# A change to a kernel

A Trainium2 kernel in raw Bass. Each change is traced through the code before it is run; then its result is given, and at the end why.

## The inputs

From the reference program:

~~~python
kernel_name = 'mk_adaln_d2_jaxref_r8_f7acf5'
~~~

The reference program's inputs, by name, type and shape:

~~~text
L0_attn_x: float32 [2, 1024, 256]
L0_attn_Wq: float32 [256, 256]
L0_attn_bq: float32 [256]
L0_attn_Wk: float32 [256, 256]
L0_attn_bk: float32 [256]
L0_attn_Wv: float32 [256, 256]
L0_attn_bv: float32 [256]
L0_ffn_gate_w: float32 [64, 256]
L0_ffn_gu_w: float32 [64, 128, 256]
L0_ffn_dp_w: float32 [64, 256, 64]
L0_ffn_sh_gate_w: float32 [64, 256]
L0_ffn_sh_up_w: float32 [64, 256]
L0_ffn_sh_down_w: float32 [256, 64]
L0_ffn_sh_gate1_w: float32 [1, 256]
L0_c: float32 [2, 256]
L0_wmod: float32 [256, 1536]
L1_attn_W_query: float32 [256, 256]
L1_attn_W_key: float32 [256, 256]
L1_attn_W_value: float32 [256, 256]
L1_attn_W_out: float32 [256, 256]
L1_attn_b_out: float32 [256]
L1_ffn_W_q: float32 [256, 128]
L1_ffn_keys: float32 [2, 64, 64]
L1_ffn_down_embed: float32 [512, 256]
L1_ffn_up_embed: float32 [512, 256]
L1_ffn_gate_w: float32 [256, 1024]
L1_ffn_up_w: float32 [256, 1024]
L1_ffn_down_w: float32 [1024, 256]
L1_c: float32 [2, 256]
L1_wmod: float32 [256, 1536]
~~~

## The kernel

This version passes the check below. Parts that the changes do not touch are left out, as marked.

~~~python
from contextlib import ExitStack
import concourse.bass as bass
from concourse import mybir
F32 = mybir.dt.float32
F32R = mybir.dt.float32r
BF16 = mybir.dt.bfloat16
U32 = mybir.dt.uint32
ALU = mybir.AluOpType
ACT = mybir.ActivationFunctionType
AX = mybir.AxisListType
P = 128
BATCH, SEQ, D = 2, 1024, 256
T = BATCH * SEQ
NT = T // P
TB = SEQ // P
KC = D // P
GW = 512
NG = T // GW
GB = SEQ // GW
# ... lines 20 to 22 left out
HEADS, HD = 16, 16
# ... lines 24 to 28 left out
HQ = 4
MASKED = -1.0e30
REPLACED = -3.0e38
# ... lines 32 to 35 left out
    shape = list(v.shape)
    shape[axis] = n
# ... lines 38 to 44 left out
def build(nc, a):
# ... lines 46 to 54 left out
    def sb(stack, name, shape, dt=F32):
        return stack.enter_context(nc.sbuf_tensor(name, shape, dt))
    with ctx:
        wt_dram = nc.dram_tensor("router_weights_t", (2 * PAIRS0, T), F32, kind="Internal").ap()
        qk_dram = nc.dram_tensor("qk_parts", (2, 3, BATCH * D, SEQ), BF16, kind="Internal").ap()
        ps = ctx.enter_context(nc.psum_tensor("ps", [P, 8, GW], F32))
# ... lines 61 to 77 left out
        ident_b = cbf[:, 0:P]
        mask_s = cbf[:, P:2 * P]
# ... lines 80 to 88 left out
        def ln_stats(g, link):
# ... lines 90 to 95 left out
            nc.vector.tensor_scalar(veps[:, 4 * g:4 * g + 4], mv[:, 4 * g:4 * g + 4, 1], EPS, None,
                                    ALU.add).then_inc(s_var, 1)
# ... lines 98 to 103 left out
        def ln_transposes(g, bank):
            for c in range(KC):
                for j in range(4):
                    last = nc.tensor.transpose(ps[:, bank + c, j * P:(j + 1) * P],
                                               xn[:, 4 * g + j, c * P:(c + 1) * P], ident)
            return last
        def ln_modulate(layer, shift, scale, g, bank):
            for c in range(KC):
                last = nc.scalar.activation(h_t[:, c, g * GW:(g + 1) * GW], ps[:, bank + c, :], ACT.Identity,
# ... lines 113 to 115 left out
        def high_h(layer, shift, scale, g, bank):
            for c in range(KC):
                last = nc.scalar.activation(h_hi[:, c, g * GW:(g + 1) * GW], ps[:, bank + c, :], ACT.Identity,
# ... lines 119 to 138 left out
        def guard(g, tmp, link):
# ... lines 140 to 142 left out
            link(nc.vector.scalar_tensor_tensor(g, tmp[0], -1.0, tmp[1], ALU.add, ALU.mult))
        def mod_finish(layer, link, src, parts):
            for part in parts:
# ... lines 146 to 148 left out
                last = nc.vector.tensor_scalar(m[:, 2:4, :], m[:, 2:4, :], 1.0, None, ALU.add)
            return last
        kept = len(held)
        with ExitStack() as st:
# ... lines 153 to 164 left out
            probs = sb(st, "probs", [P, 3, SEQ])
            probs_t = sb(st, "probs_t", [P, 2, SEQ])
# ... lines 167 to 180 left out
            with nc.Block() as block:
# ... lines 182 to 225 left out
                def _(dve):
# ... lines 227 to 243 left out
                    for g in range(NG):
# ... lines 245 to 249 left out
                        for m in range(KC):
                            dve.wait_ge(s_proj, 6 * g + 2 + m + 1)
                            nc.vector.tensor_scalar(kt[:, m, g * GW:(g + 1) * GW], ps[:, 4 + m, :],
                                                    bqk[:, 1, m:m + 1], None, ALU.add).then_inc(s_pev_d, 1)
# ... lines 254 to 325 left out
            s_sc, s_mx, s_exp, s_pt, s_ptd, s_pta, s_av, s_out = [sem(n) for n in
# ... lines 327 to 329 left out
            with nc.Block() as block:
# ... lines 331 to 334 left out
                def _(pe):
                    def scores(t):
# ... lines 337 to 340 left out
                        for lo in range(0, n, GW):
                            w = min(GW, n - lo)
                            out = ps[:, 2 * (t % 2) + lo // GW, 0:w]
                            diag = lo + w == n
                            for k in range(KC):
                                last = nc.tensor.matmul(out, qt[:, k, t * P:(t + 1) * P],
                                                        kt[:, k, b * SEQ + lo:b * SEQ + lo + w],
                                                        start=k == 0, stop=k == KC - 1 and not diag)
                            if diag:
                                last = nc.tensor.matmul(out[:, w - P:w], ident_b, mask_s, start=False, stop=True)
# ... lines 351 to 388 left out
                def _(act):
                    for t in range(NT + 1):
                        if t < NT:
                            n = (t % TB + 1) * P
                            act.wait_ge(s_mx, t + 1)
                            if t >= 3:
                                act.wait_ge(s_pt, pt_count(t - 2) - 1)
                            nc.scalar.activation(probs[:, t % 3, 0:n],
                                                 ps[:, 2 * (t % 2):2 * (t % 2) + 2, :].rearrange("p a n -> p (a n)")[:, 0:n],
                                                 ACT.Exp, bias=nmx[:, t:t + 1], scale=D ** -0.5,
                                                 accum_out=zs[:, t:t + 1]).then_inc(s_exp, 1)
# ... lines 400 to 407 left out
                def _(dve):
                    link = chain("b_dve", dve)
                    def output(u):
                        dve.wait_ge(s_av, u + 1)
                        link(nc.vector.scalar_tensor_tensor(att[:, u % 2, :], ps[:, 6 + u % 2, 0:D],
                                                            rz[:, u:u + 1], bv[:, :], ALU.mult, ALU.add))
                        link(nc.vector.tensor_tensor(att2[:, u % 2, :], att[:, u % 2, :], ga[:, u // TB, :], ALU.mult))
                        nc.vector.tensor_tensor(x_tok[:, u, :], x_tok[:, u, :], att2[:, u % 2, :],
                                                ALU.add).then_inc(s_out, 1)
                    for t in range(NT + 1):
                        if t < NT:
                            n = (t % TB + 1) * P
                            dve.wait_ge(s_sc, t + 1)
                            link(nc.vector.reduce_max(
                                mx[:, t:t + 1],
                                ps[:, 2 * (t % 2):2 * (t % 2) + 2, :].rearrange("p a n -> p (a n)")[:, 0:n], AX.X))
                            nc.vector.tensor_scalar(nmx[:, t:t + 1], mx[:, t:t + 1], -(D ** -0.5), None,
                                                    ALU.mult).then_inc(s_mx, 1)
# ... lines 426 to 440 left out
        wqkv1 = sb(ctx, "wqkv1", [P, 3, KC, D])
        rzb0 = sb(ctx, "rzb0", [P, KC, SEQ])
# ... lines 443 to 445 left out
        with ExitStack() as st:
# ... lines 447 to 459 left out
            with nc.Block() as block:
                @block.sync
                def _(sp):
# ... lines 463 to 465 left out
                    for n, w in enumerate(("wq1", "wk1", "wv1")):
                        sp.dma_start(wqkv1[:, n], a[w].rearrange("(k p) n -> p k n", p=P)).then_inc(s_w1, 16)
# ... lines 468 to 471 left out
                def _(act):
# ... lines 473 to 485 left out
                    for g in range(NG):
# ... lines 487 to 492 left out
                        if g == 0:
                            act.wait_ge(s_w1, 48)
                            nc.scalar.copy(wq1_hi[:, :, :, :], wqkv1[:, :, :, :]).then_inc(s_w1hi, 1)
# ... lines 496 to 503 left out
                def _(dve):
                    link = chain("c_dve", dve)
                    def choose(g):
# ... lines 507 to 513 left out
                        for t in range(4 * g, 4 * g + 4):
                            last = nc.vector.match_replace(lrep[:, t, :], top[:, t, :], lg[:, t, 0:E0], REPLACED)
                        link(last)
                        link(nc.vector.tensor_tensor(sel[:, ts, :], lrep[:, ts, :], lg[:, ts, 0:E0], ALU.not_equal))
                    def weigh(g):
                        ts = slice(4 * g, 4 * g + 4)
                        dve.wait_ge(s_exd, g + 1)
                        nc.vector.tensor_scalar(esg[:, ts], esg[:, ts], 1.0, None, ALU.add)
                        link(nc.vector.tensor_tensor(ex[:, ts, :], ex[:, ts, :], sel[:, ts, :], ALU.mult))
                        link(nc.vector.tensor_reduce(zsum[:, ts], ex[:, ts, :], AX.X, ALU.add))
# ... lines 524 to 543 left out
                def _(pool):
# ... lines 545 to 550 left out
                    nc.gpsimd.tensor_tensor(wq1_lo[:, :, :, :], wqkv1[:, :, :, :], wq1_hi[:, :, :, :].bitcast(F32),
# ... lines 552 to 585 left out
        def ffn(tag, layer, pairs, w_ap, weighted, raw_in, side=None):
            with ExitStack() as st:
# ... lines 588 to 592 left out
                wbc = sb(st, f"{tag}_wbc", [P, 3, SEQ]) if weighted else None
# ... lines 594 to 598 left out
                out_t = sb(st, f"{tag}_out", [P, KC, SEQ])
                wb_in = [S(f"wb{i}") for i in range(3)]
                s_whi, s_wlo, s_gu, s_silu, s_t, s_int, s_ihi, s_ilo, s_dn, s_acc, s_tr, s_add = [S(n) for n in
                    ("whi", "wlo", "gu", "silu", "t", "int", "ihi", "ilo", "dn", "acc", "tr", "add")]
# ... lines 603 to 613 left out
                with nc.Block() as block:
                    @block.sync
                    def _(sp):
                        def load(b, q, slot):
# ... lines 618 to 625 left out
                            if weighted:
# ... lines 627 to 633 left out
                                for e in range(2):
                                    row = wt_dram[bass.ds(rows_at[e], 1), b * SEQ:(b + 1) * SEQ]
                                    sp.dma_start(wbc[e * (P // 2):(e + 1) * (P // 2), slot, :],
                                                 row.to_broadcast([P // 2, SEQ])).then_inc(wb_in[slot], 16)
# ... lines 638 to 646 left out
                    def _(pe):
                        def gate_up(b, u, s):
                            slot, g = s // 2, s % 2
                            cols = slice(b * SEQ + g * GW, b * SEQ + (g + 1) * GW)
# ... lines 651 to 765 left out
                    def _(dve):
# ... lines 767 to 778 left out
                        def add_back(b):
                            for t in range(TB):
                                dve.wait_ge(s_tr, b * TB + t + 1)
                                nc.vector.tensor_tensor(x_tok[:, b * TB + t, :], ps[:, 4 + t % 4, 0:D],
                                                        x_tok[:, b * TB + t, :], ALU.add).then_inc(s_add, 1)
# ... lines 784 to 842 left out
        KR = 6 * HD
        KM = KR + 3
# ... lines 845 to 854 left out
        with ExitStack() as vst:
            vs = sb(vst, "v_ones", [P, NU, TB, 2 * HD])
            qk = sb(vst, "qk", [P, 2, 2 * HQ, SEQ], BF16)
            qk_t = h_t[:, :, :].bitcast(BF16).rearrange("p k (s h n) -> p (k s) h n", s=1, h=HQ)
            qs = [qk[:, 0, 0:HQ, :], qk[:, 0, HQ:, :], qk_t[:, 0]]
            ks = [qk[:, 1, 0:HQ, :], qk[:, 1, HQ:, :], qk_t[:, 1]]
            mparts = sb(vst, "mparts", [P, 3 * HQ * TB], BF16)
            mrow = sb(vst, "mrow", [3 * HQ * TB, P], BF16)
            parts = sb(vst, "parts", [P, 4, 3, GW], BF16)
            part1, part2, part3 = [parts[:, :, n, :] for n in range(3)]
            qk_in = [sem(f"f_qk{i}") for i in range(3)]
            s_sts = [sem(f"e_st{i}") for i in range(4)]
            def load_qk(sp, v):
                slot = v % 3
                rows = qk_dram.rearrange("w n (u d) t -> w n d u t", d=HD)
                for r, n in ((0, 3), (3, 2), (5, 1)):
                    for i in range(n):
# ... lines 872 to 874 left out
                        sp.dma_start(ks[slot][at, :, :],
                                     rows[1, 3 - n, :, v * HQ:(v + 1) * HQ, :]).then_inc(qk_in[slot], 16)
            with ExitStack() as st:
# ... lines 878 to 885 left out
                with nc.Block() as block:
                    @block.sync
                    def _(sp):
                        for j in range(NJ):
                            g, w, m = j // 4, (j // 2) % 2, j % 2
                            b, col = g // GB, (g % GB) * GW
                            if j == 8:
                                for i in range(4):
                                    sp.wait_ge(s_sts[i], 16 * 2)
# ... lines 895 to 898 left out
                            sp.dma_start(qk_dram[w, :, b * D + m * P:b * D + (m + 1) * P, col:col + GW]
                                         .rearrange("n p c -> p n c"), parts[:, j % 4]).then_inc(s_sts[j % 4], 16)
                    @block.scalar
                    def _(act):
# ... lines 903 to 910 left out
                        for g in range(NG):
                            if g + 1 < NG:
                                modulate(g + 1)
                            for j in range(4 * g, 4 * g + 4):
                                act.wait_ge(s_proj, 6 * g + j % 4 + 1)
                                if j >= 4:
                                    act.wait_ge(s_sts[j % 4], 16 * (j // 4))
# ... lines 918 to 925 left out
                    def _(dve):
# ... lines 927 to 932 left out
                        nc.vector.memset(qk[KR:KM, 1, :, :], 1.0)
# ... lines 934 to 939 left out
                                if j >= 4:
                                    dve.wait_ge(s_p3, j - 3)
                                nc.vector.tensor_tensor(rest[:, j % 4, :], ps[:, 2 + j % 4, :], part1[:, j % 4, :],
                                                        ALU.subtract).then_inc(s_rest, 1)
                    @block.gpsimd
                    def _(pool):
                        ln_pool(pool, 2, range(2))
                        low_h(pool, 0, s_h).then_inc(s_hlo, 1)
                        for g in range(NG):
                            if g + 2 < NG:
                                ln_pool(pool, 2, (g + 2,))
                            if g + 1 < NG:
                                low_h(pool, g + 1, s_h).then_inc(s_hlo, 1)
                            for j in range(4 * g, 4 * g + 4):
                                pool.wait_ge(s_p2, j + 1)
                                nc.gpsimd.tensor_tensor(part3[:, j % 4, :], rest[:, j % 4, :], part2[:, j % 4, :],
                                                        ALU.subtract).then_inc(s_p3, 1)
                    @block.tensor
                    def _(pe):
                        pe.wait_ge(s_ln, 1)
                        ln_transposes(0, 0).then_inc(s_lnt, 1)
                        for g in range(NG):
                            pe.wait_ge(s_h, g + 1)
                            for w in range(2):
                                for m in range(KC):
                                    if g:
                                        pe.wait_ge(s_p1, 4 * (g - 1) + 2 * w + m + 1)
                                        pe.wait_ge(s_rest, 4 * (g - 1) + 2 * w + m + 1)
                                    for n, wt in enumerate((wq_hi, wq_lo)):
                                        for k in range(KC):
                                            nc.tensor.matmul(ps[:, 2 + 2 * w + m, :], wt[:, w, k, m * P:(m + 1) * P],
                                                             h_hi[:, k, g * GW:(g + 1) * GW],
                                                             start=n == 0 and k == 0, stop=False)
                            if g + 1 < NG:
                                pe.wait_ge(s_ln, g + 2)
                                ln_transposes(g + 1, 0).then_inc(s_lnt, 1)
                            pe.wait_ge(s_hlo, g + 1)
                            for w in range(2):
                                for m in range(KC):
                                    for k in range(KC):
                                        last = nc.tensor.matmul(ps[:, 2 + 2 * w + m, :], wq_hi[:, w, k, m * P:(m + 1) * P],
                                                                h_lo[:, k, g * GW:(g + 1) * GW],
                                                                start=False, stop=k == KC - 1)
                                    last.then_inc(s_proj, 1)
                            for m in range(2):
                                if g:
                                    pe.wait_ge(s_v, 4 * (g - 1) + 2 * m + 2)
                                for i in range(2):
                                    t = 4 * g + 2 * m + i
                                    for n, (h, wt) in enumerate(((h_hi, wq_hi), (h_hi, wq_lo), (h_lo, wq_hi))):
                                        for k in range(KC):
                                            last = nc.tensor.matmul(ps[:, 6 + m, i * D:(i + 1) * D],
                                                                    h[:, k, t * P:(t + 1) * P], wt[:, 2, k, :],
                                                                    start=n == 0 and k == 0, stop=n == 2 and k == KC - 1)
                                last.then_inc(s_proj, 1)
            with ExitStack() as st:
                tiles = [(0, j) for j in range(4)] + [(1, j) for j in range(8)]
                NTI = len(tiles)
                STEPS = NTI * HQ
                LAG = 2
                EARLY, LATE_ROWS = 10, 3
                entries = []
                for v in range(NV + 1):
                    for n in range(HQ * TB):
                        if v < NV:
                            entries.append((v, n))
                        if v and n == LATE_ROWS:
                            entries.append((v - 1, HQ * TB))
                place = {e: n for n, e in enumerate(entries)}
                ahead = place[0, HQ * TB] + 1 + EARLY
                due = [min(len(entries), ahead + (at * 3 + min(h, 2) + 1) * (HQ * TB + 1) // (3 * NTI))
                       for at in range(NV * NTI) for h in range(HQ)]
                p_pre = xn[:, :, :].rearrange("p (r a) d -> p r (a d)", a=2)
                p_post = rzb0[:, :, :].rearrange("p k (r n) -> p (k r) n", n=GW)
                diagonal = [n for n, (g, j) in enumerate(tiles) if j >= 4 * g]
                def p_tiles(at):
                    n = (at % 3) * HQ
                    return p_pre[:, n:n + HQ, :] if n < 8 else p_post
                def p_tile(at, h):
                    n = (at % 3) * HQ + h
# ... lines 1020 to 1025 stand in the diff
                s_cst = [sem("f_cst0"), sem("f_cst1")]
                def width(n):
                    g, j = tiles[n]
                    return (4 * g + 4 - max(4 * g, j)) * P
                with nc.Block() as block:
                    @block.sync
                    def _(sp):
                        def rows(v):
                            slot = v % 3
                            sp.wait_ge(s_mx, place[v, HQ * TB] + 1)
                            sp.dma_start(qs[slot][KR:KM, :, :].rearrange("p h (i q) -> p (h i) q", q=P),
                                         mrow[:, :]).then_inc(s_rows, 16)
                        def store(v):
                            b = v // (NV // BATCH)
                            sp.wait_ge(s_cx, 2 * (v + 1))
                            for h in range(HQ):
                                u = (v * HQ + h) % HEADS
                                at = slice((u % TB) * HD, (u % TB + 1) * HD)
                                k = u // TB
                                for dst, r in ((cxt, 32 * h), (zb, 32 * h + HD)):
                                    sp.dma_start(dst[at, k, b * SEQ:(b + 1) * SEQ].bitcast(F32),
                                                 cx[r:r + HD, v % 2, :]).then_inc(s_cst[v % 2], 16)
                        for i in range(4):
                            sp.wait_ge(s_sts[i], 16 * NG)
                        load_qk(sp, 2)
                        sp.dma_start(wo[:, :, :], a["wo1"].rearrange("(k p) n -> p k n", p=P)).then_inc(s_wo, 16)
                        sp.dma_start(bo[:, :], a["bo1"]).then_inc(s_wo, 16)
                        rows(0)
                        for v in range(NV):
                            if v and v + 2 < NV:
                                sp.wait_ge(s_st, v * STEPS)
                                load_qk(sp, v + 2)
                            if v:
                                store(v - 1)
                            if v + 1 < NV:
                                rows(v + 1)
                        store(NV - 1)
                    @block.gpsimd
                    def _(pool):
                        for v in range(NV):
                            for n in diagonal:
                                at = v * NTI + n
                                pool.wait_ge(s_exp, (at + 1) * HQ)
                                here = p_tiles(at)[:, :, 0:P]
                                nc.gpsimd.affine_select(here, here, pattern=[[0, HQ], [1, P]], base=0,
                                                        channel_multiplier=-1, compare_op=ALU.is_ge,
                                                        fill=0.0).then_inc(s_msk, 1)
                    @block.tensor
                    def _(pe):
                        def max_item(v, n):
                            at = place[v, n]
                            bank = 2 * (at % 2)
                            if at >= 2:
                                pe.wait_ge(s_mx, at - 1)
                            if n == HQ * TB:
                                pe.wait_ge(s_mp, v + 1)
                                nc.tensor.transpose(ps[0:3 * HQ * TB, bank, 0:64].bitcast(BF16), mparts[:, :],
                                                    ident_b).then_inc(s_si, 1)
                                return
                            if n == 0:
                                pe.wait_ge(qk_in[v % 3], 12 * 16 * (v // 3 + 1))
                            h, i = divmod(n, TB)
# ... lines 1088 to 1099 stand in the diff
                            q0 = max(4 * g, j)
                            wd = width(n)
                            s = (v * NTI + n) * HQ + h
                            if n == 0 and h == 0:
                                pe.wait_ge(s_rows, 16 * (v + 1))
                            if s == 2 * STEPS:
                                pe.wait_ge(s_fill, 1)
                            if s >= 3:
                                pe.wait_ge(s_exp, s - 2)
                            out = ps[:, 4 + s % 3, 0:wd]
                            last = nc.tensor.matmul(out, ks[v % 3][0:KM, h, j * P:(j + 1) * P],
                                                    qs[v % 3][0:KM, h, q0 * P:q0 * P + wd], start=True, stop=True)
                            last.then_inc(s_st, 1)
                        def av_tiles(at):
                            v, n = divmod(at, NTI)
                            g, j = tiles[n]
                            off = (max(4 * g, j) - 4 * g) * P
                            if j == 0 and at:
                                pe.wait_ge(s_cx, 2 * v + g)
                            if n in diagonal:
                                pe.wait_ge(s_msk, v * len(diagonal) + diagonal.index(n) + 1)
                            else:
                                pe.wait_ge(s_exp, (at + 1) * HQ)
                            for h in range(HQ):
                                last = nc.tensor.matmul(ps[32 * h:32 * h + 32, 7, off:GW], vs[:, v * HQ + h, j, :],
                                                        p_tile(at, h)[:, 0:GW - off],
                                                        start=j == 0, stop=j == 4 * g + 3)
                            last.then_inc(s_av, 1)
                        done = ahead
                        for e in entries[0:ahead]:
                            max_item(*e)
                        for at in range(NV * NTI):
                            v, n = divmod(at, NTI)
                            for h in range(HQ):
                                st_tile(v, n, h)
                                for e in entries[done:due[at * HQ + h]]:
                                    max_item(*e)
                                done = max(done, due[at * HQ + h])
                            if at >= LAG:
                                av_tiles(at - LAG)
                        for at in range(NV * NTI - LAG, NV * NTI):
                            av_tiles(at)
                    @block.scalar
                    def _(act):
                        def context(v, g):
                            act.wait_ge(s_av, v * NTI + (4 if g == 0 else NTI))
                            if g == 0 and v >= 2:
                                act.wait_ge(s_cst[v % 2], STORED * (v // 2))
                            nc.scalar.copy(cx[:, v % 2, g * GW:(g + 1) * GW], ps[:, 7, :]).then_inc(s_cx, 1)
                        for at in range(NV * NTI):
                            v, n = divmod(at, NTI)
                            w = width(n)
                            if n == LAG and v:
                                context(v - 1, 1)
                            if n == LAG + 4:
                                context(v, 0)
                            if at >= 3:
                                act.wait_ge(s_av, at - 2)
                            for h in range(HQ):
                                s = at * HQ + h
                                act.wait_ge(s_st, s + 1)
                                nc.scalar.activation(p_tile(at, h)[:, 0:w], ps[:, 4 + s % 3, 0:w], ACT.Exp,
                                                     scale=HD ** -0.5).then_inc(s_exp, 1)
                        context(NV - 1, 1)
                    @block.vector
                    def _(dve):
                        def maximum(v, n):
                            at = place[v, n]
                            bank = 2 * (at % 2)
                            dve.wait_ge(s_si, at + 1)
                            if n == HQ * TB:
                                if v:
                                    dve.wait_ge(s_rows, 16 * v)
                                nc.vector.tensor_copy(mrow[:, :], ps[0:3 * HQ * TB, bank, 0:64].bitcast(BF16))\
                                    .then_inc(s_mx, 1)
# ... lines 1175 to 1189 stand in the diff
                            link(nc.vector.tensor_scalar(part[0], m, -1.0, None, ALU.mult), 0)
# ... lines 1191 to 1197 stand in the diff
                                minus_max(v)
                        dve.wait_ge(s_st, (NV - 2) * STEPS)
                        for i in range(2):
                            dve.wait_ge(s_cst[i], STORED * (NV // BATCH // 2))
                        link = chain("f_norm", dve)
                        for g in range(GB):
                            normed(g, link)
        with ExitStack() as keep:
            de = sb(keep, "de_t", [P, KC, NEXP])
            ue = sb(keep, "ue", [P, NEXP // P, D])
            us = sb(keep, "us", [P, NT, NA + NKEY + 1])
            ud = sb(keep, "ud", [P, NT, NA + NKEY])
            with ExitStack() as mid:
                rt = sb(mid, "rt", [P, NT, 2, NKEY])
                with ExitStack() as st:
                    wq = sb(st, "wq_r", [P, KC, R1])
                    keys = sb(st, "keys", [P, 2, NKEY])
                    qr = sb(st, "qr", [P, T])
                    out_t = sb(st, "att_out_t", [P, 2, KC, GW])
                    bg = sb(st, "bias_gate", [P, KC, BATCH])
                    s_w, s_emb, s_bg, s_o, s_gate, s_tr, s_add, s_cn, s_ln, s_lnt, \
                        s_h, s_hhi, s_q, s_qe, s_r, s_rea, s_red = [sem(f"g_{n}") for n in
                            ("w", "embed", "bias", "o", "gate", "tr", "add", "norm",
                             "ln", "lnt", "h", "h_hi", "q", "qe", "r", "re_act", "re_dve")]
                    score_bank = [0, 4, 0, 4, 0, 4, 2, 6]
                    def score_banks(n):
                        return ps[:, score_bank[n]:score_bank[n] + 2, 0:2 * NKEY].rearrange("p h (t k) -> p h t k", t=2)
                    raw_in_mlp = [sem(f"i_raw{i}") for i in range(3)]
                    with nc.Block() as block:
                        @block.sync
                        def _(sp):
                            sp.dma_start(wq[:, :, :], a["wq_r"].rearrange("(k p) n -> p k n", p=P)).then_inc(s_w, 16)
                            for half in range(2):
                                sp.dma_start(keys[half * 64:(half + 1) * 64, :, :],
                                             a["keys"].rearrange("t d k -> d t k")).then_inc(s_w, 16)
                            sp.dma_start(de[:, :, :], a["de_t"].rearrange("(k p) e -> p k e", p=P)).then_inc(s_emb, 16)
                            sp.dma_start(ue[:, :, :], a["ue"].rearrange("(e p) h -> p e h", p=P)).then_inc(s_emb, 16)
                            for i in range(2):
                                sp.wait_ge(s_cst[i], STORED * (NV // 2))
                            for q in range(3):
                                sp.dma_start(raw[:, q, :], a["mlp"][q * P:(q + 1) * P, :]).then_inc(raw_in_mlp[q], 16)
                            sp.wait_ge(s_emb, 32)
                        @block.scalar
                        def _(act):
                            def routed(n):
                                act.wait_ge(s_r, n + 1)
                                nc.scalar.copy(rt[:, 2 * n:2 * n + 2, :, :], score_banks(n)).then_inc(s_rea, 1)
                            act.wait_ge(s_bg, 1)
                            for g in range(NG + 2):
                                if g < NG:
                                    act.wait_ge(s_o, g + 1)
                                    if g >= 2:
                                        act.wait_ge(s_tr, 2 * (g - 1))
                                    for m in range(KC):
                                        last = nc.scalar.activation(out_t[:, g % 2, m, :], ps[:, m, :], ACT.Identity,
                                                                    bias=bg[:, m, g // GB:g // GB + 1],
                                                                    scale=mod_col(1, GATE_A, m, g // GB))
                                    last.then_inc(s_gate, 1)
                                if g >= 2:
                                    act.wait_ge(s_q, g - 1)
                                    nc.scalar.copy(qr[:, (g - 2) * GW:(g - 1) * GW], ps[:, 2 + g % 2, :]).then_inc(s_qe, 1)
                                if g == NG:
                                    for n in range(TB // 2):
                                        routed(n)
                                if 1 <= g <= NG:
                                    act.wait_ge(s_lnt, g)
                                    ln_modulate(1, SHIFT_B, SCALE_B, g - 1, 6).then_inc(s_h, 1)
                                    high_h(1, SHIFT_B, SCALE_B, g - 1, 6).then_inc(s_hhi, 1)
                            for n in range(TB // 2 + 1, TB, 2):
                                routed(n)
                        @block.vector
                        def _(dve):
                            link = chain("g_dve", dve)
                            dve.wait_ge(s_wo, 32)
                            nc.vector.tensor_tensor(bg[:, :, :], modc[:, 1, GATE_A * KC:(GATE_A + 1) * KC, :],
                                                    bc(bo[:, :], 2, BATCH), ALU.mult).then_inc(s_bg, 1)
                            for i in range(2):
                                dve.wait_ge(s_cst[i], STORED * (NV // 2))
                            normed(GB, link).then_inc(s_cn, 1)
                            for g in range(NG):
                                for i in range(2):
                                    dve.wait_ge(s_tr, 2 * g + i + 1)
                                    t = 4 * g + 2 * i
                                    last = nc.vector.tensor_tensor(x_tok[:, t:t + 2, :],
                                                                   ps[:, 4 + i, :].rearrange("p (t d) -> p t d", t=2),
                                                                   x_tok[:, t:t + 2, :], ALU.add)
# ... lines 1284 to 1298 left out
                        def _(pe):
                            def scores(n):
                                if 2 <= n < 6:
                                    pe.wait_ge(s_rea, n - 1)
                                for half in range(2):
                                    for w in range(2):
                                        r = slice(half * 64, half * 64 + 64)
                                        last = nc.tensor.matmul(
                                            ps[:, score_bank[n] + half, w * NKEY:(w + 1) * NKEY],
                                            qr[r, w * SEQ + n * P:w * SEQ + (n + 1) * P], keys[r, w, :],
# ... lines 1309 to 1387 left out
                def route_dve(dve, k):
# ... lines 1389 to 1401 left out
                    elif k == 4:
                        nc.vector.tensor_copy(idf[:, :, :, :], ids[:, :, :, :])
                        for t in range(NT):
                            last = nc.vector.tensor_tensor(cand[:, t], bc(srt[:, t, 0, :], 2, TOPK),
                                                           bc(srt[:, t, 1, :], 1, TOPK), ALU.add)
# ... lines 1407 to 1411 left out
                    elif k == 6:
                        for t in range(NT):
                            last = nc.vector.match_replace(csel[:, t].rearrange("p i j -> p (i j)"), ctop[:, t, :],
                                                           cand[:, t].rearrange("p i j -> p (i j)"), REPLACED)
# ... lines 1416 to 1420 left out
                    elif k == 8:
                        link(nc.vector.tensor_reduce(cntj[:, :, :], csel, AX.X, ALU.add))
# ... lines 1423 to 1431 left out
                    elif k == 11:
                        link(nc.vector.tensor_reduce(ud[:, :, 0:NA], eqa, AX.X, ALU.add))
                    elif k < RANKS + NT:
# ... lines 1435 to 1438 left out
                        link(nc.vector.tensor_reduce(ud[:, t, NA:], eq[:, :, :], AX.X, ALU.add))
                        if t == NT - 1:
                            dve.wait_ge(s_ce, 1)
                            link(nc.vector.tensor_tensor(flat(cprob), flat(cprob), flat(csel), ALU.mult))
                            link(nc.vector.tensor_reduce(rowp[:, :, :], cprob, AX.X, ALU.add))
                            nc.vector.tensor_reduce(zc[:, :], rowp[:, :, :], AX.X, ALU.add).then_inc(s_zd, 1)
                    elif k == RANKS + NT:
# ... lines 1446 to 1449 left out
                        link(nc.vector.tensor_reduce(far_s[:, :], far[:, :, :], AX.X, ALU.add))
# ... lines 1451 to 1460 left out
            with ExitStack() as st:
# ... lines 1462 to 1465 left out
                sel_b = wqkv1[:, :, :, :].rearrange("p w k n -> p (w k n)")[:, 0:NEXP // 2].bitcast(BF16)
# ... lines 1467 to 1477 left out
                s_sc, s_silu, s_cf, s_chi, s_clo, s_up, s_oe, s_tr, s_add, s_store = [sem(f"j_{n}") for n in
                    ("sc", "silu", "cf", "chi", "clo", "up", "oe", "tr", "add", "store")]
                ROWS = NA + NKEY + 1
                with nc.Block() as block:
# ... lines 1482 to 1523 left out
                    def _(dve):
# ... lines 1525 to 1538 left out
                        for j in range(units):
# ... lines 1540 to 1547 left out
                            if e == NE - 1:
                                dve.wait_ge(s_pe, j - 2)
                                nc.vector.tensor_tensor(pexp[:, 0, cols], ps[:, 6 + g % 2, :], pexp[:, 0, cols],
                                                        ALU.add).then_inc(s_far, 1)
# ... lines 1552 to 1561 left out
                        def add(g):
                            for t in range(4 * g, 4 * g + 4):
                                dve.wait_ge(s_tr, t + 1)
                                nc.vector.tensor_tensor(x_tok[:, t, :], ps[:, 6 + t % 2, 0:D], x_tok[:, t, :],
                                                        ALU.add).then_inc(s_add, 1)
                        for u in range(units):
# ... lines 1568 to 1577 left out
                            if e == 3 and g:
                                add(g - 1)
                        low(units - 1)
                        finish(NG - 1)
                        add(NG - 1)
# ... lines 1583 to 1698 left out
def kernel(**inputs):
# ... lines 1700 to 1704 left out
    aps["out"] = nc.dram_tensor("out_x", (BATCH, SEQ, D), F32, kind="ExternalOutput").ap()
# ... lines 1706 to 1708 left out
~~~

## The check

Each version is built for the chip and then run in the instruction-level simulator with its race detector on. The run must end, and the outputs must be finite and agree with the reference within bounds. A version can fail by a data race, a semaphore race, a deadlock, NaN or inf, wrong values, a read of memory that it has not written, or a refusal by the build. The simulator fills memory that was never written with NaN and refuses most reads of bytes that still belong to an earlier tile.

## Change 1, to the kernel above

~~~diff
--- before.py
+++ after.py
@@ -1020,6 +1020,8 @@
                     return p_pre[:, n, :] if n < 8 else p_post[:, n - 8, :]
                 hmax = sb(st, "hmax", [P, 2, HQ * TB])
                 hrest = sb(st, "hrest", [P, HQ * TB])
+                causal = sb(st, "causal", [P, SEQ])
+                masked = parts[:, :, :, :].rearrange("p a n c -> p (a n c)").bitcast(F32).rearrange("p (a n) -> p a n", n=SEQ)
                 cx = raw[:, :, :].rearrange("p q n -> p (q n)")[:, 0:2 * SEQ].rearrange("p (a n) -> p a n", a=2)
                 s_si, s_mx, s_dch, s_mp, s_rows, s_st, s_exp, s_av, s_cx, s_fill, s_msk = [sem(f"f_{n}") for n in
                     ("s", "mx", "dve", "mp", "rows", "st", "exp", "av", "cx", "fill", "msk")]
@@ -1088,12 +1090,9 @@
                             k = (i + 1) * P
                             for lo in range(0, k, GW):
                                 wd = min(GW, k - lo)
-                                diag = lo + wd == k
                                 out = ps[:, bank + lo // GW, 0:wd]
                                 last = nc.tensor.matmul(out, qs[v % 3][0:KR, h, i * P:(i + 1) * P],
-                                                        ks[v % 3][0:KR, h, lo:lo + wd], start=True, stop=not diag)
-                                if diag:
-                                    last = nc.tensor.matmul(out[:, wd - P:wd], ident_b, mask_s, start=False, stop=True)
+                                                        ks[v % 3][0:KR, h, lo:lo + wd], start=True, stop=True)
                             last.then_inc(s_si, 1)
                         def st_tile(v, n, h):
                             g, j = tiles[n]
@@ -1175,15 +1174,18 @@
                                 return
                             i = n % TB
                             k = (i + 1) * P
-                            nc.vector.reduce_max(hmax[:, v % 2, n:n + 1],
-                                                 ps[:, bank:bank + 2, :].rearrange("p a n -> p (a n)")[:, 0:k],
-                                                 AX.X).then_inc(s_mx, 1)
+                            if at >= 3:
+                                dve.wait_ge(s_mx, at - 2)
+                            nc.vector.tensor_tensor_reduce(
+                                masked[:, at % 3, 0:k], ps[:, bank:bank + 2, :].rearrange("p a n -> p (a n)")[:, 0:k],
+                                causal[:, SEQ - k:SEQ], 1.0, REPLACED, ALU.add, ALU.max,
+                                accum_out=hmax[:, v % 2, n:n + 1]).then_inc(s_mx, 1)
                         def minus_max(v):
                             m = hmax[:, v % 2, :]
                             part = [mparts[:, n * HQ * TB:(n + 1) * HQ * TB] for n in range(3)]
                             def link(ins, k):
                                 ins.then_inc(s_dch, 1)
-                                dve.wait_ge(s_dch, 3 * v + k + 1)
+                                dve.wait_ge(s_dch, 3 * v + k + 2)
                             dve.wait_ge(s_mx, place[v, HQ * TB - 1] + 1)
                             if v:
                                 dve.wait_ge(s_si, place[v - 1, HQ * TB] + 1)
@@ -1191,7 +1193,12 @@
                             link(nc.vector.scalar_tensor_tensor(hrest[:, :], m, -1.0, part[0], ALU.mult, ALU.subtract), 1)
                             link(nc.vector.tensor_copy(part[1], hrest[:, :]), 2)
                             nc.vector.tensor_tensor(part[2], hrest[:, :], part[1], ALU.subtract).then_inc(s_mp, 1)
+                        nc.vector.memset(causal[:, 0:SEQ - P], 0.0)
+                        nc.vector.tensor_copy(causal[:, SEQ - P:SEQ], mask_s).then_inc(s_dch, 1)
+                        dve.wait_ge(s_dch, 1)
                         nc.vector.memset(ks[2][KR:KM, :, :], 1.0).then_inc(s_fill, 1)
+                        for i in range(4):
+                            dve.wait_ge(s_sts[i], 16 * NG)
                         for v, n in entries:
                             maximum(v, n)
                             if n == HQ * TB - 1:
~~~

### Trace

1. The diff, in order.
- New tile `causal` [P, SEQ] F32. New view `masked` over `parts`, shape (a, SEQ) in F32.
- `max_item`: the mask matmul goes, and each score matmul becomes `start=True, stop=True`. Banks 0-3, `s_si`.
- `maximum`: `reduce_max` becomes `tensor_tensor_reduce` on `ps`, `causal`, `masked[:, at % 3]`, `hmax`, with a new self-wait on `s_mx`.
- `link` in `minus_max`: the waited value of `s_dch` grows by 1.
- DVE prologue: a memset and a copy into `causal`, an `s_dch` increment and wait, then four waits on `s_sts`.

2. Shape of `masked`. `parts` is [P, 4, 3, 512] BF16: 6144 elements, 12288 bytes. As F32 that is 3072 elements, and with n=1024 it gives a=3. Slots 0, 1, 2 sit at bytes 0, 4096 and 8192, and `at % 3` stays inside. The largest write, k=1024, fills a slot exactly.

3. Does anything still use `parts` when the first `masked` write lands? In the earlier block the three parts are produced, and SP stores `parts[:, j % 4]` with `.then_inc(s_sts[j % 4], 16)`. With j // 4 = g over NG = 4 there are 16 stores, four per semaphore, so each ends at 64. DVE now runs `dve.wait_ge(s_sts[i], 16 * NG)`, which is 64, for all four before any entry. 64 is the total, so no partial mix of increments can meet it. The producers of `parts` precede those stores, and the printed body of the new block uses `parts` only through `masked`. SP waits on the same values before `load_qk(sp, 2)`, and no clear is printed. The reuse is ordered.

4. Who writes `causal` before it is read? `memset(causal[:, 0:SEQ - P])` covers columns 0-895, and `tensor_copy(causal[:, SEQ - P:SEQ], mask_s)` covers 896-1023. Together they cover all 1024. The copy goes from BF16 SBUF to F32 SBUF, so it widens and -1e30 keeps its rounded BF16 value. `mask_s` is still what the earlier version fed to its mask matmul in this same loop, so its bytes are alive.

5. Is the memset finished when a reduction reads columns below 896? Only the copy carries `s_dch`. The Trainium skill's Vector engine page says that the next op does not start until the pipe empties, but warns that the drain does not make a same-engine read after write safe. It also says that one intervening DVE op or a semaphore removes the staleness. Between memset and first reader stand the copy, a wait on its completion, and the `ks[2]` memset. The first entry, n=0, reads only `causal[:, 896:1024]`, which the waited copy wrote. `choose` shows the same form: several `match_replace` calls, with `link(last)` covering them before all of `lrep` is read. The queue is FIFO and the copy's completion follows the memset's, so both halves are covered.

6. Do the numbers of the reduction equal the old ones? The removed matmul with `ident_b` stationary added mask[q, key] to the last P columns. The new operand `causal[:, SEQ - k:SEQ]` has k columns. For i=0, k=128: mask only. For i=3, k=512: 384 zeros, then the mask. For i=7, k=1024: 896 zeros, then the mask. The mask lands on the diagonal block each time. The op is (score + causal) * 1.0, then max from -3.0e38. Every row keeps its diagonal score, so the maximum is a real score. Masked entries are near -1e30, finite and above the seed.

7. Operand legality. One tensor input is PSUM, the other SBUF; the PSUM page allows at most one PSUM tensor input. Output, accumulator and `causal` are F32 in SBUF. The argument order out, in0, in1, scale, scalar, op0, op1 is consistent with the values given. There is only one SBUF tensor input, so the two-quadrant hazard does not arise.

8. PSUM groups without the mask matmul. For i=7, lo=0 writes bank `bank` and lo=512 writes bank `bank+1`; each is a lone matmul with start and stop. For i=4, k=640: widths 512 and 128, and DVE reads exactly 640 contiguous columns. `last.then_inc(s_si, 1)` still fires once per item. PE reuses a pair at `at >= 2` after `s_mx >= at - 1`, meaning item at-2 is complete. Banks 4-6 and 7 are untouched. No collision follows.

9. Slot reuse in `masked`. Item `at` waits `s_mx >= at - 2`. Each item, the `mrow` copy included, increments once, so item m completes at m+1. At at=3: value 1, item 0 done, the previous user of slot 0. At at=40: value 38, item 37 done. At the last reduction the same offset holds. If at-3 was an `mrow` copy, the slot's older writer is at-6, which completed earlier. Only DVE increments `s_mx` and the target is already behind it in the queue, so no cycle forms.

10. `s_dch` values. The prologue gives 1. `minus_max(0)` links k=0, 1, 2 and waits 2, 3, 4. For v=1 the values are 5, 6, 7: 3*1+0+2 = 5. For the last v, the base 3v+1 before k=0 agrees. Every wait is exactly the current count, with no mixed increments. The printed lines name no other user of this semaphore.

11. `hmax`. `minus_max(v)` waits `s_mx >= place[v, 31] + 1` before reading, so accumulator results are in. Slot v % 2 is rewritten for v+2 after the linked `hrest` op that last reads it. This closes.

12. Could the prologue waits stall the block? The stores behind `s_sts` were issued in the earlier block and need nothing from this one. `s_fill` is incremented ahead of them, so PE's `s == 2 * STEPS` wait is served.

13. Space. `causal` adds 4 KiB in the inner stack beside the small `hmax` and `hrest`. The full total cannot be formed, since other allocations are left out. The earlier inner stack, on top of the same outer tiles, is already closed.

14. Weighing. The riskiest new access is the first `masked` write over `parts`, closed by `dve.wait_ge(s_sts[i], 16 * NG)`; next is `causal`, closed by the `s_dch` wait. Counts, shapes and mask alignment agree. Residual risk is the unseen space total and the build's view of the fused reduction. The forecast is a pass.

Verdict before the run: it passes the check (chance of passing: 86 in 100).

### Result

The version passed the check. It also gave the right result on a Trainium2 chip.

## Why change 1 passed

A near version failed with a data race:

~~~text
RaceCondition: Single-core race (core 0)
WRITE(wqkv1) without proper synchronization with prior op WRITE(wqkv1) which is DVE instruction #683, but this WRITE is only synchronized with DVE instructions through #681.
Prior Instruction I-7371 : DVE TENSOR_TENSOR_REDUCE_ADD_MAX wait:S[f_s]>=1 out=[dt.float32@wqkv1_set:[[1536, 128], [1, 128]], dt.float32@hmax_set:[[64, 128], [1, 1]]] in=[dt.float32@ps_set:[[4096, 128], [1, 128]], dt.float32@causal_set+896:[[1024, 128], [1, 128]], -300000000000000000000000000000000000000, 1] isa_opcode=174 verify=True op_name=TENSOR_TENSOR_REDUCE_ADD_MAX rd1_en=True subdim=0 shape=CustomDveShape.TTSS imm2=0.0 row=1 perf_max=0 stateful=False 
[cut]
~~~

From that version to this one:

~~~diff
--- before.py
+++ after.py
@@ -1022,5 +1022,5 @@
                 hrest = sb(st, "hrest", [P, HQ * TB])
                 causal = sb(st, "causal", [P, SEQ])
-                masked = wqkv1[:, :, :, :].rearrange("p w k n -> p (w k n)")[:, 0:SEQ]
+                masked = parts[:, :, :, :].rearrange("p a n c -> p (a n c)").bitcast(F32).rearrange("p (a n) -> p a n", n=SEQ)
                 cx = raw[:, :, :].rearrange("p q n -> p (q n)")[:, 0:2 * SEQ].rearrange("p (a n) -> p a n", a=2)
                 s_si, s_mx, s_dch, s_mp, s_rows, s_st, s_exp, s_av, s_cx, s_fill, s_msk = [sem(f"f_{n}") for n in
@@ -1175,6 +1175,8 @@
                             i = n % TB
                             k = (i + 1) * P
+                            if at >= 3:
+                                dve.wait_ge(s_mx, at - 2)
                             nc.vector.tensor_tensor_reduce(
-                                masked[:, 0:k], ps[:, bank:bank + 2, :].rearrange("p a n -> p (a n)")[:, 0:k],
+                                masked[:, at % 3, 0:k], ps[:, bank:bank + 2, :].rearrange("p a n -> p (a n)")[:, 0:k],
                                 causal[:, SEQ - k:SEQ], 1.0, REPLACED, ALU.add, ALU.max,
                                 accum_out=hmax[:, v % 2, n:n + 1]).then_inc(s_mx, 1)
@@ -1196,4 +1198,6 @@
                         dve.wait_ge(s_dch, 1)
                         nc.vector.memset(ks[2][KR:KM, :, :], 1.0).then_inc(s_fill, 1)
+                        for i in range(4):
+                            dve.wait_ge(s_sts[i], 16 * NG)
                         for v, n in entries:
                             maximum(v, n)
~~~

The place most easily broken is the full-size output that each `tensor_tensor_reduce` must write, although only its accumulator in `hmax` is used. These writes come back to the same bytes. In this version `masked[:, at % 3, 0:k]` rotates three slots, and `if at >= 3: dve.wait_ge(s_mx, at - 2)` makes item at wait until item at-3, the previous writer of its slot unless it was the `mrow` copy, has completed; each item raises `s_mx` by one.

The near version wrote every item into one area, `masked[:, 0:k]` over `wqkv1`, with no such wait. Its message names that: a WRITE of `wqkv1` against the prior WRITE by DVE instruction #683, synchronized only through #681. The later instruction is cut off; likely it is the next reduction. The deciding rule comes from the message read with the code, where only DVE writes `masked`: two writes of the same bytes on DVE need a completed wait or an explicit drain between them, queue order not being enough for the checker.

Moving the scratch to `parts` adds one more need: the earlier block's stores out of `parts` must have landed. `dve.wait_ge(s_sts[i], 16 * NG)` asks for 64 on each of four semaphores, the total of four stores each. No run with the scratch in `parts` and without that wait is shown.

The trace in hindsight. The forecast was right. Step 9 decided it, with step 3 for the reuse of `parts`. Step 9 says "at=40: value 38, item 37 done", which recounts correctly: 40-2 = 38, and item 37 completes at 38. Step 14 ranked the first write over `parts` as riskiest and left out the slot rotation, the place where the near version broke. Step 5 leans partly on the likeness to `choose`; its firmer support is the in-order queue and the waited copy. Step 3's account of the producers of `parts`, and step 13's space total, rest partly on left-out lines; the pass settles the space doubt and the build's acceptance of the fused reduction, and the chip run gave the right result.

To carry over. When a reduction is replaced by a fused instruction that also writes a full-size scratch output, check that each rewrite of that scratch waits for the completion of its previous writer, even on the same engine.
